# A change to a kernel

A Trainium2 kernel in raw Bass. Each change is traced through the code before it is run; then its result is given, and at the end why.

## The inputs

From the reference program:

~~~python
kernel_name = 'mk_gnn_preln_d4_gnn_r32_09e8a2'
~~~

The reference program's inputs, by name, type and shape:

~~~text
x: float32 [50000, 64]
src: int32 [50000]
dst: int32 [50000]
edge_attr_4: float32 [50000, 4]
edge_attr_5: float32 [50000, 5]
edge_weight: float32 [50000]
L0_gnn_W_lin: float32 [64, 128]
L0_gnn_b_lin: float32 [128]
L0_gnn_W_edge: float32 [5, 128]
L0_gnn_b_edge: float32 [128]
L0_gnn_att: float32 [1, 2, 128]
L0_gnn_bias: float32 [64]
L1_gnn_WM: float32 [4, 128, 64]
L1_gnn_bM: float32 [4, 64]
L1_gnn_WU: float32 [4, 1216, 64]
L1_gnn_bU: float32 [4, 64]
L1_gnn_gamma_t: float32 [4, 64]
L1_gnn_beta_t: float32 [4, 64]
L1_gnn_Wmix: float32 [4, 64, 64]
L1_gnn_bmix: float32 [4, 64]
L1_gnn_gamma_o: float32 [4, 64]
L1_gnn_beta_o: float32 [4, 64]
L2_gnn_W1: float32 [64, 64]
L2_gnn_W2: float32 [64, 64]
L3_gnn_weight: float32 [64, 64]
L3_gnn_bias: float32 [64]
~~~

## The kernel

This version passes the check below. Parts that the changes do not touch are left out, as marked.

~~~python
import numpy as np
import concourse.bass as bass
import concourse.mybir as mybir
from concourse.alu_op_type import AluOpType as ALU
from contextlib import ExitStack
F32 = mybir.dt.float32
BF16 = mybir.dt.bfloat16
I32 = mybir.dt.int32
ACT = mybir.ActivationFunctionType
AX = mybir.AxisListType
P = 128
N = 50000
E = 50000
D = 64
LAYERS = 4
TILES = 392
ROWS = TILES * P
HALF = TILES // 2
COLS = HALF * P
TB = 4
STEPS = TILES // TB
EB = TB * P
PAIRS = TB // 2
DPAIRS = 7
DSTEPS = HALF // DPAIRS
DC = DPAIRS * P
DM = DC // 2
PAD_KEY = ROWS - 1
# ... lines 29 to 34 left out
NSCALE = 1.0 / float(np.sqrt(N))
S0W = 130
PAYW = 8
# ... lines 38 to 44 left out
    def __init__(self, eng, sem, base=0, per=None):
        self.eng, self.sem, self.base, self.per, self.n = eng, sem, base, per, 0
# ... lines 47 to 93 left out
def gather(pool, out, table, index):
    return pool.indirect_dma_start(out=out, out_offset=None, in_=table,
                                   in_offset=bass.IndirectOffsetOnAxis(ap=index, axis=0))
def passed(eng, sems):
    eng.sem_inc(sems("passed"), 1)
def node_rows(table, g, q, n=PAIRS):
    return table.rearrange("(g q p) d -> g p q d", g=2, p=P)[g][:, bass.ds(q, n), :]
def program(nc, io, out):
    with ExitStack() as ctx:
        sems = Sems(nc)
# ... lines 104 to 106 left out
        def sb(name, shape, dt=F32):
            return ctx.enter_context(nc.sbuf_tensor(name, shape, dt))
        K = {}
# ... lines 110 to 130 left out
        K["ident"] = sb("ident", [P, P])
        K["fold"] = sb("fold", [P, P])
        K["dst_src"] = sb("dst_src", [P, TILES], I32)
# ... lines 134 to 152 left out
        with nc.sbuf_tensor("U", [P, COLS], F32) as U:
            K["U"] = U
# ... lines 155 to 159 left out
        with PhaseSems(nc, "end_", sems) as own:
            pna_end(nc, K, own)
        sum_edges(nc, K, sems, 0, K["table1"], "dst")
        with PhaseSems(nc, "hid_", sems) as own:
            conv_hidden(nc, K, own)
        sum_edges(nc, K, sems, 1, K["table2"], "dst")
        with PhaseSems(nc, "cou_", sems) as own:
            conv_out(nc, K, own)
        sum_edges(nc, K, sems, 2, K["table3"], "src")
# ... lines 169 to 183 stand in the diff
def start(nc, K, sems):
    io = K["io"]
    with nc.Block() as block:
        @block.sync
        def _(sp):
            sp.dma_start(K["ident"][:], io["consts"][:, 0:P]).then_inc(sems("const_in"), 16)
            sp.dma_start(K["fold"][:], io["consts"][:, P:2 * P]).then_inc(sems("const_in"), 16)
            sp.dma_start(K["dst_src"][:], io["src_cols"]).then_inc(sems("const_in"), 16)
            for name in ("att_scan", "pna_scan", "sum_scan"):
                table = K[name][ROWS:ROWS + 1, :]
                sp.dma_start(table, io["zeros"][:, 0:table.shape[1]]).then_inc(sems("const_in"), 16)
            sp.wait_ge(sems("const_in"), 96)
class Turn:
    def __init__(self, rep, i, at, steps=STEPS):
        self.rep, self.i, self.at, self.steps, self.h = rep, i, at, steps, at % 2
        self.s = i * 2 + at
    def n(self, k=1):
        return self.rep * (self.steps * k) + self.i * (2 * k) + (self.at + 1) * k
    def slot(self, k=16):
        return self.rep * (self.steps // 2 * k) + self.i * k + (self.at // 2 + 1) * k
def pipeline(eng, sem, parts, rep=0, steps=STEPS, peel=0):
    total = steps * sum(k for _, _, k in parts)
    lag = max([peel] + [l for l, _, _ in parts])
    turns = (steps - lag) // 2
    per_turn = 2 * sum(k for _, _, k in parts)
    link = Link(eng, sem, rep * total)
    def time(t, i=0, inside=False):
        for l, part, k in parts:
            if inside or 0 <= t - l < steps:
                before = link.n
                turn = Turn(rep, i, t - l, steps)
                turn.first = not inside and t - l < 2
                part(turn, link)
                assert link.n == before + k, (part, link.n - before, k)
    for t in range(lag):
        time(t)
    done = link.n
    with eng.Fori(0, turns) as i:
        link.base, link.n = rep * total + done + i * per_turn, 0
        time(lag, i, True)
        time(lag + 1, i, True)
    link.base, link.n = rep * total, done + turns * per_turn
    for t in range(lag + 2 * turns, steps + lag):
        time(t)
def sort_edges(nc, K, sems):
    io = K["io"]
    nblk = SORTF // P
    with ExitStack() as ctx:
        sb = lambda n, s, dt=F32: ctx.enter_context(nc.sbuf_tensor("sort_" + n, s, dt))
# ... lines 233 to 239 left out
        index = sb("index", [P, SORTF])
        signs = sb("signs", [P, LEVELS, SORTF])
        buf = [sb("a", [P, SORTF]), sb("b", [P, SORTF])]
        ps = ctx.enter_context(nc.psum_tensor("sort_ps", [P, SORTF], F32))
        ps2 = ctx.enter_context(nc.psum_tensor("sort_ps2", [P, SORTF], F32))
        loaded, turned, to_turn = sems("sort_in"), sems("sort_turned"), sems("sort_to_turn")
        ident = K["ident"]
# ... lines 247 to 347 left out
        sb = lambda n, s, dt=F32: ctx.enter_context(nc.sbuf_tensor("mask_" + n, s, dt))
# ... lines 349 to 351 left out
        both = [sb("both0", [r, 2, EB], BF16), sb("both1", [r, 2, EB], BF16)]
# ... lines 353 to 381 left out
        sb = lambda n, s, dt=F32: ctx.enter_context(nc.sbuf_tensor("deg_" + n, s, dt))
        pb = lambda n: ctx.enter_context(nc.psum_tensor("deg_" + n, [P, 512], F32))
# ... lines 384 to 392 left out
        before, total = pb("before"), pb("total")
# ... lines 394 to 401 left out
        index, got = sb("index", [P, 2, TB], I32), sb("got", [P, 2, TB, PAYW])
        pay_in, packed, put = sems("deg_pay_in"), sems("deg_packed"), sems("deg_put")
        index_in, got_in, stored = sems.pair("deg_index_in"), sems.pair("deg_got"), sems.pair("deg_stored")
# ... lines 405 to 484 left out
                link(V.tensor_scalar(flat(K["amp"]), tot[:], NSCALE / DELTA, None, ALU.mult))
                link(V.tensor_scalar(tot[:], tot[:], 0.5, None, ALU.max))
                link(V.reciprocal(cum[:], tot[:]))
                link(V.scalar_tensor_tensor(flat(K["att"]), cum[:], DELTA * NSCALE, flat(K["has"]), ALU.mult, ALU.mult))
# ... lines 489 to 530 left out
        V = self.nc.vector
# ... lines 532 to 542 left out
        V = self.nc.vector
# ... lines 544 to 548 left out
def per_feature(v, n=TB):
    return v.unsqueeze(1).broadcast_to([P, n, v.shape[1]])
# ... lines 551 to 553 left out
        sb = lambda n, s, dt=F32: ctx.enter_context(nc.sbuf_tensor("att_" + n, s, dt))
        pb = lambda n, s: ctx.enter_context(nc.psum_tensor("att_" + n, s, F32))
        x, h_ = sb("x", [P, 2, PAIRS, 2, D]), sb("h", [P, 2, PAIRS, 2 * D])
        w = sb("w", [P, 4 * D])
        bias, att = sb("bias", [P, 2 * D]), sb("att", [P, 2 * D])
# ... lines 559 to 561 left out
        turn = Turned(nc, sb, pb, sems, "att", 2 * D)
# ... lines 563 to 614 left out
def attention_edges(nc, K, sems):
    io = K["io"]
    with ExitStack() as ctx:
        sb = lambda n, s, dt=F32: ctx.enter_context(nc.sbuf_tensor("ate_" + n, s, dt))
        pb = lambda n, s: ctx.enter_context(nc.psum_tensor("ate_" + n, s, F32))
        w_edge, att, sel = sb("w_edge", [6, 2 * D]), sb("att", [P, 2]), sb("sel", [2, P])
        index = sb("index", [P, 2, TB], I32)
        pay = sb("pay", [P, 2, TB, PAYW])
        mask = sb("mask", [2, 2, 2, EB], BF16)
        got, gots = sb("got", [P, 2, TB, 2 * D]), sb("gots", [P, 2, TB, 2])
# ... lines 625 to 637 left out
        n_ = lambda name: sems("ate_" + name)
        index_in, pay_in, mask_in, got_in, stored = (sems.pair("ate_" + n) for n in
                                                     ("index_in", "pay_in", "mask_in", "got", "stored"))
        with nc.Block() as block:
            @block.sync
            def _(sp):
# ... lines 644 to 646 left out
                def loads(t, link):
                    if not t.first:
                        sp.wait_ge(got_in[t.h], t.slot(32 * TB) - 32 * TB)
                    sp.dma_start(index[:, t.h, :], K["src_src"][:, bass.ds(t.s * TB, TB)]).then_inc(index_in[t.h], 16)
                    sp.wait_ge(n_("pay_turned"), t.n())
                    sp.dma_start(pay[:, t.h].rearrange("p j c -> p (j c)"),
                                 K["pay_sorted"][:, bass.ds(t.s * (TB * PAYW), TB * PAYW)]).then_inc(pay_in[t.h], 16)
                    sp.wait_ge(n_("mask_used"), t.n())
                    for a in range(2):
                        sp.dma_start(mask[a:a + 1, t.h].rearrange("p a f -> p (a f)"),
                                     K["mask_src"][bass.ds(t.s, 1), :]).then_inc(mask_in[t.h], 16)
                pipeline(sp, None, [(0, loads, 0)], peel=2)
            @block.gpsimd
            def _(pool):
# ... lines 661 to 672 stand in the diff
                ident = K["ident"]
                pe.wait_ge(loaded, 48)
                def turn_pay(t, link):
                    pe.wait_ge(pay_in[t.h], t.slot())
                    pe.wait_ge(n_("payT"), t.n())
                    for j in range(TB):
                        last = nc.tensor.transpose(psP[:, j * P:(j + 1) * P], pay[:, t.h, j, :], ident[:])
                    last.then_inc(n_("pay_turned"), 1)
                def turn_back(t, link):
                    pe.wait_ge(n_("num"), t.n() + 2)
                    pe.wait_ge(n_("out"), t.n(2))
                    for j in range(TB):
                        nc.tensor.transpose(psN[:, j, :], num[:, t.h, j * P:(j + 1) * P], ident[:])
                        last = nc.tensor.transpose(psD[:, j, 0:2], den[:, t.h, j * P:(j + 1) * P], ident[0:2, 0:2])
                    last.then_inc(n_("back"), 1)
                def messages(t, link):
# ... lines 689 to 691 left out
                    for j in range(TB):
                        nc.tensor.matmul(psX[:, j * P:(j + 1) * P], got[:, t.h, j, :], ident[:], start=True, stop=False)
                        last = nc.tensor.matmul(psX[:, j * P:(j + 1) * P], w_edge[:], payT[0:6, j * P:(j + 1) * P],
                                                start=False, stop=True)
                    last.then_inc(n_("x_summed"), 1)
                def scores(t, link):
                    pe.wait_ge(n_("xT"), t.n() + 1)
                    pe.wait_ge(n_("score"), t.n())
                    for j in range(TB):
                        nc.tensor.matmul(psS[:, j * P:(j + 1) * P], gots[:, t.h, j, :], ident[:], start=True, stop=False)
                        last = nc.tensor.matmul(psS[:, j * P:(j + 1) * P], att[:], xT[:, t.h, j * P:(j + 1) * P],
                                                start=False, stop=True)
                    last.then_inc(n_("scored"), 1)
# ... lines 705 to 713 left out
            def _(act):
                S = nc.scalar
# ... lines 716 to 724 stand in the diff
                    act.wait_ge(n_("back"), t.n() + 2)
                    act.wait_ge(stored[t.h], t.slot())
                    S.copy(out[:, t.h, :, 0:2 * D], psN[:]).then_inc(n_("out"), 1)
                    S.copy(out[:, t.h, :, 2 * D:S0W], psD[:, :, 0:2]).then_inc(n_("out"), 1)
                    act.wait_ge(n_("out"), t.n(2) + 2)
                    act.dma_start(K["att_scan"][0:ROWS, :].rearrange("(t p) c -> p t c", p=P)[:, bass.ds(t.s * TB, TB), :],
                                  out[:, t.h]).then_inc(stored[t.h], 16)
                def exponents(t, link):
                    act.wait_ge(n_("diff"), t.n())
                    act.wait_ge(n_("p_spread"), t.n())
                    S.activation(p[:], diff[:], ACT.Exp).then_inc(n_("p"), 1)
                    act.wait_ge(n_("down"), t.n())
                    S.activation(r0[:], down[:], ACT.Exp).then_inc(n_("r0"), 1)
# ... lines 738 to 782 left out
    def __init__(self, nc, sb, pb, sems, name, width=D):
        self.nc, self.width = nc, width
        self.hT = sb(name + "_hT", [P, 2, PAIRS * P])
        self.psT = pb(name + "_psT", [P, 2, 512])
        self.psR = pb(name + "_psR", [P, 2, max(512, TB * width)])
        self.ready, self.turned, self.copied, self.multiplied, self.used = (
            sems(name + "_" + n) for n in ("ready", "turned", "copied", "multiplied", "used"))
# ... lines 790 to 818 left out
def store_rows(act, table, rows, q, sem, pairs=PAIRS):
    for g in range(2):
        act.dma_start(node_rows(table, g, q, pairs), rows.rearrange("p (k g) c -> p k g c", g=2)[:, :, g, :]).then_inc(sem, 16)
def attention_nodes(nc, K, sems):
    io = K["io"]
    with ExitStack() as ctx:
        sb = lambda n, s, dt=F32: ctx.enter_context(nc.sbuf_tensor("atn_" + n, s, dt))
        pb = lambda n, s: ctx.enter_context(nc.psum_tensor("atn_" + n, s, F32))
        index, got = sb("index", [P, 2, TB], I32), sb("got", [P, 2, TB, S0W])
        x, x1, h_ = sb("x", [P, 2, PAIRS, 2, D]), sb("x1", [P, 2, TB, D]), sb("h", [P, 2, PAIRS, 2 * D])
        half_has, dens = sb("half_has", [P, HALF, 2]), sb("dens", [P, TB, 2])
        heads, both = sb("heads", [P, TB, 2, D]), sb("both", [P, TB, D])
# ... lines 831 to 834 left out
        loaded, x_in, got_in = sems("atn_in"), sems.pair("atn_x_in"), sems.pair("atn_got")
        x1_stored, hT_stored, rows_stored = sems.pair("atn_x1_stored"), sems.pair("atn_hT_stored"), sems.pair("atn_rows_stored")
        x1_ready, used = sems("atn_x1_ready"), sems("atn_got_used")
        with nc.Block() as block:
# ... lines 839 to 884 left out
            def _(act):
# ... lines 886 to 894 left out
                def keep_rows(t, link):
                    act.wait_ge(turn.multiplied, t.n() + 2)
                    act.wait_ge(rows_stored[t.h], t.slot(32))
                    nc.scalar.copy(rows[:, t.h], turn.product(t.h)).then_inc(turn.used, 1)
                    act.wait_ge(turn.used, t.n() + 2)
                    store_rows(act, K["msg_table"], rows[:, t.h], t.s * PAIRS, rows_stored[t.h])
# ... lines 901 to 903 left out
            def _(pe):
                pe.wait_ge(loaded, 32)
                pipeline(pe, None, [(1, lambda t, link: turn.turn(pe, t, h_, K["ident"]), 0),
                                    (2, lambda t, link: turn.multiply(pe, t, w), 0)])
        stores_done(nc, sems, [(x1_stored, 32), (hT_stored, 16), (rows_stored, 32)], 0)
def pna_edges(nc, K, sems, rep):
    with ExitStack() as ctx:
# ... lines 911 to 916 stand in the diff
        psS, psM = pb("psS", [P, 2, EB]), pb("psM", [P, 2, EB])
        psB = pb("psB", [P, 2, TB, 2 * D])
        n_ = lambda name: sems("pne_" + name)
        index_in, mask_in, got_in, stored = (sems.pair("pne_" + n) for n in ("index_in", "mask_in", "got", "stored"))
        ident = K["ident"]
        with nc.Block() as block:
            @block.sync
            def _(sp):
                def loads(t, link):
                    if not t.first:
                        sp.wait_ge(got_in[t.h], t.slot(16 * TB) - 16 * TB)
                    sp.dma_start(index[:, t.h, :], K["dst_src"][:, bass.ds(t.s * TB, TB)]).then_inc(index_in[t.h], 16)
                    sp.wait_ge(n_("scanned"), t.n())
                    sp.dma_start(mask[:, t.h].rearrange("p a f -> p (a f)"),
                                 K["mask_dst"][bass.ds(t.s, 1), :].broadcast_to([P, 2 * EB])).then_inc(mask_in[t.h], 16)
                pipeline(sp, None, [(0, loads, 0)], rep, peel=2)
            @block.gpsimd
# ... lines 934 to 949 stand in the diff
                        last = nc.tensor.transpose(psM[:, t.h, j * P:(j + 1) * P], z[:, t.h, j, D:3 * D], ident[:])
                    last.then_inc(n_("turned"), 1)
                def turn_back(t, link):
                    pe.wait_ge(n_("scanned"), t.n() + 2)
                    for b, scans in enumerate((sums, tops)):
                        pe.wait_ge(n_("copied"), t.n(2) + (b - 1))
                        for j in range(TB):
                            last = nc.tensor.transpose(psB[:, b, j, :], scans[:, t.h, j * P:(j + 1) * P], ident[:])
                        last.then_inc(n_("back"), 1)
                pipeline(pe, None, [(0, turn, 0), (1, turn_back, 0)], rep)
            @block.scalar
            def _(act):
                S = nc.scalar
# ... lines 963 to 969 stand in the diff
                        act.wait_ge(n_("back"), t.n(2) + (b - 1))
                        S.copy(out[:, t.h, :, b * 2 * D:(b + 1) * 2 * D], psB[:, b]).then_inc(n_("copied"), 1)
                    act.wait_ge(n_("copied"), t.n(2) + 2)
                    act.dma_start(K["pna_scan"][0:ROWS, :].rearrange("(t p) c -> p t c", p=P)[:, bass.ds(t.s * TB, TB), :],
# ... lines 974 to 976 left out
            def _(dve):
                V = nc.vector
                first = Link(dve, sems("pne_first"), rep * 2)
                first(V.memset(sums[:], 0.0))
                first(V.memset(tops[:], 0.0))
# ... lines 982 to 988 stand in the diff
                    V.tensor_tensor_scan(sums[:, t.h, :], mask[:, t.h, 0, :], psS[:, t.h, :], sums[:, 1 - t.h, EB - 1:EB],
                                         ALU.mult, ALU.add)
# ... lines 991 to 995 left out
def stores_done(nc, sems, which, rep, steps=STEPS):
    with nc.Block() as block:
        @block.sync
        def _(sp):
# ... lines 1000 to 1002 left out
            passed(sp, sems)
def pna_nodes(nc, K, sems, rep):
    io = K["io"]
    W = 3 * D
    with ExitStack() as ctx:
        sb = lambda n, s, dt=F32: ctx.enter_context(nc.sbuf_tensor("pnn_" + n, s, dt))
        pb = lambda n, s: ctx.enter_context(nc.psum_tensor("pnn_" + n, s, F32))
        index, got = sb("index", [P, 2, TB], I32), sb("got", [P, 2, TB, 4 * D])
        hT, hT2 = sb("hT", [P, 2, PAIRS * P]), sb("hT2", [P, 2, PAIRS * P])
        w_bot, w_own, w_agg = sb("w_bot", [P, 2 * D]), sb("w_own", [P, 2 * D]), sb("w_agg", [P, 3, W])
        bM, bU, tiny = sb("bM", [P, D]), sb("bU", [P, 1]), sb("tiny", [P, 1])
        mq, m2 = sb("mq", [P, TB, 2 * D]), sb("m2", [P, TB, D])
        base = sb("base", [P, TB, D])
# ... lines 1016 to 1023 stand in the diff
        agg_of = lambda t, a: agg[:, t.h, :, a * D:(a + 1) * D]
        with nc.Block() as block:
            @block.sync
            def _(sp):
                lay = lambda a: a[bass.ds(rep, 1)].rearrange("o p c -> p (o c)")
                sp.dma_start(w_bot[:], lay(io["w_bot"])).then_inc(loaded, 16)
                sp.dma_start(w_own[:], lay(io["w_own"])).then_inc(loaded, 16)
                sp.dma_start(w_agg[:].rearrange("p c w -> p (c w)"), lay(io["w_agg"])).then_inc(loaded, 16)
                sp.dma_start(bM[:], lay(io["bM"])).then_inc(loaded, 16)
                sp.dma_start(bU[:], lay(io["bU"])).then_inc(loaded, 16)
                def loads(t, link):
                    index_loads(nc, sp, K, sems, "pnn", t, index[:].rearrange("p h (k g) -> p h k g", g=2), "end_dst", t.s)
                    sp.wait_ge(n_("own"), t.n())
                    sp.dma_start(hT[:, t.h], K["hT"][:, bass.ds(t.s * (PAIRS * P), PAIRS * P)]).then_inc(hT_in[t.h], 16)
# ... lines 1038 to 1047 left out
            def _(dve):
# ... lines 1049 to 1052 left out
                first(V.tensor_scalar(bU[:], bU[:], NSCALE, None, ALU.mult))
                V.sem_inc(n_("scaled"), 1)
                passed(dve, sems)
                def own(t, name, w=D):
                    return K[name][:, bass.ds(t.s * PAIRS, PAIRS), :].rearrange("p k g -> p (k g)").unsqueeze(2).broadcast_to([P, TB, w])
                def aggregate(t, link):
                    dve.wait_ge(got_in[t.h], t.slot(16 * TB))
                    dve.wait_ge(n_("agg_turned"), t.n(3))
                    link(V.tensor_tensor(mq[:], got[:, t.h, :, 0:2 * D], own(t, "inv", 2 * D), ALU.mult))
                    link(V.tensor_tensor(m2[:], mq[:, :, D:2 * D], mq[:, :, D:2 * D], ALU.mult))
# ... lines 1063 to 1069 stand in the diff
                    V.tensor_tensor(agg_of(t, 1), got[:, t.h, :, 2 * D:3 * D], base[:], ALU.add)
                    V.tensor_tensor(agg_of(t, 2), base[:], got[:, t.h, :, 3 * D:4 * D], ALU.subtract)
                    link(V.tensor_tensor(agg_of(t, 5), agg_of(t, 0), own(t, "deg"), ALU.mult))
                    V.sem_inc(n_("agg"), 1)
                    V.sem_inc(n_("got_used"), 1)
# ... lines 1075 to 1083 stand in the diff
                pipeline(dve, n_("link"), [(3, combine, 4), (0, aggregate, 7)], rep)
            @block.scalar
            def _(act):
                nc.scalar.preload_act_table(ACT.Sqrt)
                act.wait_ge(n_("scaled"), rep + 1)
                passed(act, sems)
                def root(t, link):
                    act.wait_ge(n_("var"), t.n())
                    nc.scalar.activation(agg_of(t, 3), agg_of(t, 4), ACT.Sqrt, bias=tiny[:]).then_inc(n_("std"), 1)
                def copy_agg(t, link):
# ... lines 1094 to 1100 stand in the diff
                    nc.scalar.activation(U[:, bass.ds(t.s * (PAIRS * P), PAIRS * P)], psU[:, 0:PAIRS * P],
                                         ACT.Identity, bias=bU[:]).then_inc(n_("u_kept"), 1)
                pipeline(act, None, [(0, root, 0), (1, copy_agg, 0), (4, keep_u, 0)], rep)
            @block.tensor
            def _(pe):
                pe.wait_ge(loaded, rep * 80 + 80)
                passed(pe, sems)
                def multiply_own(t, link):
# ... lines 1109 to 1124 stand in the diff
                    pe.wait_ge(hT2_in[t.h], t.slot())
                    pe.wait_ge(n_("product_used"), t.n())
# ... lines 1127 to 1136 stand in the diff
                    pe.wait_ge(n_("u"), t.n())
                    pe.wait_ge(n_("u_kept"), t.n())
                    for k in range(PAIRS):
                        last = nc.tensor.transpose(psU[:, k * P:(k + 1) * P], u2[:, t.h, k, :], ident[:])
                    last.then_inc(n_("u_turned"), 1)
                pipeline(pe, None, [(0, multiply_own, 0), (1, turn_agg, 0), (2, multiply, 0), (4, turn_u, 0)], rep)
def feature_stats(nc, K, sems, rep, name, sb, pb, gamma, beta):
    U = K["U"]
# ... lines 1145 to 1149 left out
    psF = pb("psF", [P, 512])
# ... lines 1151 to 1205 left out
    io, U = K["io"], K["U"]
    with ExitStack() as ctx:
        sb = lambda n, s, dt=F32: ctx.enter_context(nc.sbuf_tensor("mix_" + n, s, dt))
        pb = lambda n, s: ctx.enter_context(nc.psum_tensor("mix_" + n, s, F32))
# ... lines 1210 to 1212 left out
        hT, y, z = sb("hT", [P, 2, DC]), sb("y", [P, 2, DC]), sb("z", [P, 2, DC])
        psM, psB = pb("psM", [P, 2, 2, 512]), pb("psB", [P, 512])
        n_ = lambda name: sems("mix_" + name)
# ... lines 1216 to 1268 left out
    io, U = K["io"], K["U"]
    with ExitStack() as ctx:
        sb = lambda n, s, dt=F32: ctx.enter_context(nc.sbuf_tensor("pno_" + n, s, dt))
        pb = lambda n, s: ctx.enter_context(nc.psum_tensor("pno_" + n, s, F32))
# ... lines 1273 to 1275 left out
        hT, y, hn = sb("hT", [P, 2, DC]), sb("y", [P, DC]), sb("hn", [P, 2, DC])
        rows = sb("msg_rows", [P, 2, 2 * DPAIRS, D])
        psR = pb("psR", [P, 2, 2, 512])
        n_ = lambda name: sems("pno_" + name)
# ... lines 1280 to 1328 left out
def pna_end(nc, K, sems):
    C = PAIRS * P
    with ExitStack() as ctx:
        sb = lambda n, s, dt=F32: ctx.enter_context(nc.sbuf_tensor("end_" + n, s, dt))
        pb = lambda n, s: ctx.enter_context(nc.psum_tensor("end_" + n, s, F32))
        hT, x1, x2 = sb("hT", [P, 2, C]), sb("x1", [P, 2, PAIRS, 2, D]), sb("x2", [P, 2, TB, D])
        hn, rows = sb("hn", [P, TB, D]), sb("rows", [P, 2, TB, D])
        psT = pb("psT", [P, 2, 512])
        norm = Norm(nc, sb, sems, "end_norm")
        n_ = lambda name: sems("end_" + name)
        x_in = sems.pair("end_x_in")
        x2_stored, rows_stored = sems.pair("end_x2_stored"), sems.pair("end_rows_stored")
        with nc.Block() as block:
# ... lines 1342 to 1350 left out
            def _(pe):
                def turn(t, link):
                    pe.wait_ge(x_in[t.h], t.slot(48))
                    pe.wait_ge(n_("summed"), t.n())
                    for k in range(PAIRS):
                        last = nc.tensor.transpose(psT[:, t.h, k * P:(k + 1) * P], hT[:, t.h, k * P:(k + 1) * P], K["ident"][:])
# ... lines 1357 to 1389 left out
def own_nodes(K, name, t):
    return K[name][:, bass.ds(t.s * PAIRS, PAIRS), :].rearrange("p k g -> p (k g)")
def sum_edges(nc, K, sems, rep, table, order):
    by_src = order == "src"
    with ExitStack() as ctx:
# ... lines 1395 to 1401 stand in the diff
        n_ = lambda name: sems("sum_" + name)
        index_in, mask_in, got_in, stored = (sems.pair("sum_" + n) for n in ("index_in", "mask_in", "got", "stored"))
# ... lines 1404 to 1418 stand in the diff
            @block.gpsimd
# ... lines 1420 to 1430 stand in the diff
                def turn(t, link):
                    if by_src:
                        pe.wait_ge(n_("weighted"), t.n() - rep * STEPS + 2)
                    else:
                        pe.wait_ge(got_in[t.h], t.slot(16 * TB))
                    pe.wait_ge(n_("scanned"), t.n())
                    passed(pe, sems)
                    for j in range(TB):
                        last = nc.tensor.transpose(psS[:, t.h, j * P:(j + 1) * P], (z if by_src else got)[:, t.h, j, :], K["ident"][:])
                    last.then_inc(n_("turned"), 1)
                def turn_back(t, link):
                    pe.wait_ge(n_("scanned"), t.n() + 2)
                    pe.wait_ge(n_("copied"), t.n())
                    passed(pe, sems)
                    for j in range(TB):
                        last = nc.tensor.transpose(psB[:, t.h, j * D:(j + 1) * D], sums[:, t.h, j * P:(j + 1) * P], K["ident"][0:D, 0:D])
                    last.then_inc(n_("back"), 1)
                pipeline(pe, None, [(0, turn, 0), (1, turn_back, 0)], rep)
            @block.vector
            def _(dve):
# ... lines 1451 to 1461 stand in the diff
                    dve.wait_ge(mask_in[t.h], t.slot())
                    link(V.tensor_tensor_scan(sums[:, t.h, :], mask[:, t.h, :], psS[:, t.h, :], sums[:, 1 - t.h, EB - 1:EB], ALU.mult, ALU.add))
                    V.sem_inc(n_("scanned"), 1)
                pipeline(dve, n_("link"), ([(0, weigh, 0)] if by_src else []) + [(1, scan, 1)], rep)
            @block.scalar
            def _(act):
                nc.scalar.preload_act_table(ACT.Square)
                def store(t, link):
                    act.wait_ge(n_("back"), t.n())
                    act.wait_ge(stored[t.h], t.slot())
                    nc.scalar.copy(out[:, t.h], psB[:, t.h, 0:TB * D].rearrange("p (j d) -> p j d", d=D)).then_inc(n_("copied"), 1)
                    act.wait_ge(n_("copied"), t.n() + 2)
                    act.dma_start(K["sum_scan"][0:ROWS, :].rearrange("(t p) c -> p t c", p=P)[:, bass.ds(t.s * TB, TB), :],
# ... lines 1475 to 1477 left out
def conv_hidden(nc, K, sems):
    io = K["io"]
    with ExitStack() as ctx:
        sb = lambda n, s, dt=F32: ctx.enter_context(nc.sbuf_tensor("hid_" + n, s, dt))
        pb = lambda n, s: ctx.enter_context(nc.psum_tensor("hid_" + n, s, F32))
        index, got = sb("index", [P, 2, TB], I32), sb("got", [P, 2, TB, D])
        y, w, rows = sb("y", [P, 2, PAIRS, 2 * D]), sb("w", [P, 2 * D]), sb("rows", [P, 2, TB, D])
        turn = Turned(nc, sb, pb, sems, "hid")
        n_ = lambda name: sems("hid_" + name)
        got_in, stored, loaded = sems.pair("hid_got"), sems.pair("hid_stored"), n_("in")
        with nc.Block() as block:
            @block.sync
            def _(sp):
                sp.dma_start(w[:], io["w1"]).then_inc(loaded, 16)
                def loads(t, link):
# ... lines 1493 to 1531 left out
def conv_out(nc, K, sems):
    io = K["io"]
    with ExitStack() as ctx:
        sb = lambda n, s, dt=F32: ctx.enter_context(nc.sbuf_tensor("cou_" + n, s, dt))
        pb = lambda n, s: ctx.enter_context(nc.psum_tensor("cou_" + n, s, F32))
        index, got = sb("index", [P, 2, TB], I32), sb("got", [P, 2, TB, D])
# ... lines 1538 to 1540 left out
        turn = Turned(nc, sb, pb, sems, "cou")
        turn3 = Turned(nc, sb, pb, sems, "cou_three")
        norm = Norm(nc, sb, sems, "cou_norm")
        n_ = lambda name: sems("cou_" + name)
        got_in, loaded, x_in = sems.pair("cou_got"), n_("in"), sems.pair("cou_x_in")
        x3_stored, rows_stored = sems.pair("cou_x3_stored"), sems.pair("cou_rows_stored")
        with nc.Block() as block:
            @block.sync
            def _(sp):
                sp.dma_start(w[:], io["w2"]).then_inc(loaded, 16)
# ... lines 1551 to 1560 stand in the diff
                    for h in range(2):
                        gathers(nc, pool, sems, "cou", Turn(0, i, h), got, K["sum_scan"],
                                index[:, h].rearrange("p (n o) -> p n o", o=1))
            @block.tensor
            def _(pe):
                pe.wait_ge(loaded, 32)
                pipeline(pe, None, [(0, lambda t, link: turn.turn(pe, t, y, K["ident"]), 0),
                                    (1, lambda t, link: turn.multiply(pe, t, w), 0),
                                    (3, lambda t, link: turn3.turn(pe, t, hn, K["ident"]), 0),
# ... lines 1570 to 1618 left out
        sb = lambda n, s, dt=F32: ctx.enter_context(nc.sbuf_tensor("fin_" + n, s, dt))
        index, got = sb("index", [P, 2, TB], I32), sb("got", [P, 2, TB, D])
        bias, x3, y = sb("bias", [P, D]), sb("x3", [P, 2, PAIRS, 2, D]), sb("y", [P, 2, TB, D])
        n_ = lambda name: sems("fin_" + name)
        got_in, stored, loaded, x_in = sems.pair("fin_got"), sems.pair("fin_stored"), n_("in"), sems.pair("fin_x_in")
# ... lines 1624 to 1674 left out
    dst = np.concatenate([g["dst"], np.full(pad, PAD_KEY, np.int32)])
# ... lines 1676 to 1712 left out
    agg = g["L1_gnn_WU"][:, D:].reshape(LAYERS, 3, 3, P, D)
# ... lines 1714 to 1723 left out
def kernel(**inputs):
# ... lines 1725 to 1728 left out
    io = {k[3:]: nc.dram_tensor(k, a.shape, mybir.dt.from_np(a.dtype), kind="ExternalInput").ap() for k, a in arrays.items()}
# ... lines 1730 to 1733 left out
~~~

## The check

Each version is built for the chip and then run in the instruction-level simulator with its race detector on. The run must end, and the outputs must be finite and agree with the reference within bounds. A version can fail by a data race, a semaphore race, a deadlock, NaN or inf, wrong values, a read of memory that it has not written, or a refusal by the build. The simulator fills memory that was never written with NaN and refuses most reads of bytes that still belong to an earlier tile. The race detector takes semaphore waits and drains, with what follows from them, as order. Queue order serves between TensorE's matmuls and transposes, except in the row-tile case below; on another engine it does not order a compute instruction's write after an earlier compute instruction's read, whatever the distance. It also counts as data races, when nothing orders them, two engines on one PSUM bank and 32-partition quadrant, reads included; two matmuls from different row tiles of one tiling mode into one bank and quadrant; and two Pool instructions in which different Q7 cores both read or both write the same 16 partitions, the cores being counted from each operand's start partition. A wait on an engine's compute instruction covers its earlier compute instructions. Most reads of SBUF or PSUM bytes last written under another tensor's name are refused, padding included.

## Change 1, to the kernel above

~~~diff
--- before.py
+++ after.py
@@ -169,15 +169,15 @@
         with PhaseSems(nc, "fin_", sems) as own:
             last_nodes(nc, K, own)
 FREE_TWO = ("att_x_used", "att_turned", "att_copied", "att_multiplied", "att_used",
-            "ate_pay_turned", "ate_mask_used", "ate_scored", "ate_back", "ate_num", "ate_px", "ate_out",
+            "ate_pay_turned", "ate_mask_used", "ate_scored", "ate_x_summed", "ate_back", "ate_num", "ate_px", "ate_out",
             "atn_got_used", "atn_turned", "atn_copied", "atn_multiplied", "atn_used",
-            "pne_turned", "pne_scanned", "pne_copied", "pnn_got_used", "pnn_multiplied", "pnn_own", "mix_mixed", "mix_biased",
+            "pne_turned", "pne_negated", "pne_scanned", "pne_copied", "pnn_got_used", "pnn_multiplied", "pnn_own", "mix_mixed", "mix_biased",
             "pno_made", "pno_multiplied", "end_summed", "sum_turned", "sum_weighted", "sum_scanned", "sum_copied",
             "hid_got_used", "hid_turned", "hid_copied", "hid_multiplied", "hid_used",
             "cou_got_used", "cou_summed", "cou_turned", "cou_copied", "cou_multiplied", "cou_used",
             "cou_three_turned", "cou_three_copied", "cou_three_multiplied", "cou_three_used", "fin_got_used")
-FREE_ONE = {"pno_rows": 4, "ate_payT": 1, "ate_xT": 1, "ate_x_summed": 1, "ate_score": 1, "ate_score_used": 1, "ate_p_spread": 1,
-            "ate_r_spread": 1, "pnn_own_used": 2, "pnn_product_used": 1, "pnn_u_kept": 1, "pnn_aggT": 3, "pnn_agg_turned": 6, "pnn_u_turned": 2}
+FREE_ONE = {"pne_got_copied": 4, "pno_rows": 4, "ate_payT": 1, "ate_xT": 1, "ate_score": 1, "ate_score_used": 1, "ate_p_spread": 1,
+            "ate_r_spread": 1, "pnn_own_used": 1, "pnn_product_used": 2, "pnn_u_kept": 1, "pnn_aggT": 3, "pnn_agg_turned": 6, "pnn_u_turned": 2}
 FREE_DMA = {"deg_stored": 16, "att_stored": 64, "ate_stored": 16, "atn_x1_stored": 32, "atn_hT_stored": 16, "atn_rows_stored": 32, "pne_stored": 16,
             "pno_hn_stored": 16, "pno_rows_stored": 32, "end_x2_stored": 32, "end_rows_stored": 32, "sum_stored": 16, "hid_stored": 32, "cou_x3_stored": 32, "cou_rows_stored": 32,
             "fin_stored": 32}
@@ -661,12 +661,15 @@
                 def gather_rows(t, link):
                     pool.wait_ge(index_in[t.h], t.slot())
                     pool.wait_ge(pay_in[t.h], t.slot())
+                    pool.wait_ge(n_("x_summed"), t.n())
+                    passed(pool, sems)
+                    for j in range(TB):
+                        gather(pool, got[:, t.h, j, :], K["att_table"],
+                               pay[:, t.h, j, PAYW - 1:PAYW].bitcast(I32)).then_inc(got_in[t.h], 16)
                     pool.wait_ge(n_("scored"), t.n())
                     passed(pool, sems)
                     for j in range(TB):
                         gather(pool, gots[:, t.h, j, :], K["att_src"], index[:, t.h, j:j + 1]).then_inc(got_in[t.h], 16)
-                        gather(pool, got[:, t.h, j, :], K["att_table"],
-                               pay[:, t.h, j, PAYW - 1:PAYW].bitcast(I32)).then_inc(got_in[t.h], 16)
                 pipeline(pool, None, [(0, gather_rows, 0)])
             @block.tensor
             def _(pe):
@@ -716,9 +719,9 @@
                 S.preload_act_table(ACT.Exp)
                 def copy_messages(t, link):
                     act.wait_ge(n_("pay_turned"), t.n() + 2)
-                    act.wait_ge(n_("x_summed"), t.n())
+                    act.wait_ge(n_("x_summed"), t.n() + 1)
                     S.copy(payT[:], psP[:]).then_inc(n_("payT"), 1)
-                    act.wait_ge(n_("x_summed"), t.n() + 1)
+                    act.wait_ge(n_("x_summed"), t.n() + 2)
                     act.wait_ge(n_("px"), t.n())
                     S.copy(xT[:, t.h, :], psX[:]).then_inc(n_("xT"), 1)
                 def store(t, link):
@@ -911,6 +914,7 @@
         sb = lambda n, s, dt=F32: ctx.enter_context(nc.sbuf_tensor("pne_" + n, s, dt))
         pb = lambda n, s: ctx.enter_context(nc.psum_tensor("pne_" + n, s, F32))
         index, mask = sb("index", [P, 2, TB], I32), sb("mask", [P, 2, 2, EB], BF16)
+        got = sb("got", [P, 2, TB, D])
         z = sb("z", [P, 2, TB, 3 * D])
         sums, tops = sb("sums", [P, 2, EB]), sb("tops", [P, 2, EB])
         out = sb("out", [P, 2, TB, 4 * D])
@@ -934,16 +938,17 @@
             def _(pool):
                 def gathers_a(t, link):
                     pool.wait_ge(index_in[t.h], t.slot())
-                    pool.wait_ge(n_("turned"), t.n())
+                    pool.wait_ge(n_("got_copied"), t.n(2))
+                    pool.wait_ge(n_("negated"), t.n())
                     passed(pool, sems)
                     for j in range(TB):
-                        gather(pool, z[:, t.h, j, D:2 * D], K["msg_table"], index[:, t.h, j:j + 1]).then_inc(got_in[t.h], 16)
+                        gather(pool, got[:, t.h, j, :], K["msg_table"], index[:, t.h, j:j + 1]).then_inc(got_in[t.h], 16)
                 pipeline(pool, None, [(0, gathers_a, 0)], rep)
             @block.tensor
             def _(pe):
                 def turn(t, link):
-                    pe.wait_ge(n_("squared"), t.n())
-                    pe.wait_ge(n_("negated"), t.n())
+                    pe.wait_ge(n_("got_copied"), t.n(2) + 4)
+                    pe.wait_ge(n_("negated"), t.n() + 2)
                     pe.wait_ge(n_("scanned"), t.n())
                     for j in range(TB):
                         nc.tensor.transpose(psS[:, t.h, j * P:(j + 1) * P], z[:, t.h, j, 0:2 * D], ident[:])
@@ -963,7 +968,9 @@
                 S.preload_act_table(ACT.Square)
                 def square(t, link):
                     act.wait_ge(got_in[t.h], t.slot(16 * TB))
-                    S.activation(z[:, t.h, :, 0:D], z[:, t.h, :, D:2 * D], ACT.Square).then_inc(n_("squared"), 1)
+                    act.wait_ge(n_("turned"), t.n())
+                    S.activation(z[:, t.h, :, 0:D], got[:, t.h], ACT.Square).then_inc(n_("got_copied"), 1)
+                    S.copy(z[:, t.h, :, D:2 * D], got[:, t.h]).then_inc(n_("got_copied"), 1)
                 def store(t, link):
                     act.wait_ge(stored[t.h], t.slot())
                     for b in range(2):
@@ -982,7 +989,8 @@
                 passed(dve, sems)
                 def negate(t, link):
                     dve.wait_ge(got_in[t.h], t.slot(16 * TB))
-                    V.tensor_scalar(z[:, t.h, :, 2 * D:3 * D], z[:, t.h, :, D:2 * D], -1.0, None, ALU.mult).then_inc(n_("negated"), 1)
+                    dve.wait_ge(n_("turned"), t.n())
+                    V.tensor_scalar(z[:, t.h, :, 2 * D:3 * D], got[:, t.h], -1.0, None, ALU.mult).then_inc(n_("negated"), 1)
                 def scan(t, link):
                     dve.wait_ge(n_("turned"), t.n() + 2)
                     dve.wait_ge(mask_in[t.h], t.slot())
@@ -1016,8 +1024,9 @@
         agg = sb("agg", [P, 2, TB, 6 * D])
         aggT = sb("aggT", [P, 2, 3, TB * P])
         u0, u1, u2 = sb("u0", [P, TB, D]), sb("u1", [P, TB, D]), sb("u2", [P, 2, PAIRS, 2 * D])
-        psO, psT = pb("psO", [P, 2, 512]), pb("psT", [P, 3, 512])
-        psH, psU = pb("psH", [P, TB, 256]), pb("psU", [P, 512])
+        psO, psU = pb("psO", [P, 512]), pb("psU", [P, 512])
+        psT = pb("psT", [P, 2, 512])
+        psH = pb("psH", [P, 2, TB, 256])
         n_ = lambda name: sems("pnn_" + name)
         loaded, got_in, hT_in, hT2_in = n_("in"), sems.pair("pnn_got"), sems.pair("pnn_hT_in"), sems.pair("pnn_hT2_in")
         ident, U = K["ident"], K["U"]
@@ -1063,7 +1072,7 @@
                     link(V.tensor_tensor(m2[:], mq[:, :, 0:D], m2[:], ALU.subtract))
                     V.tensor_scalar(agg_of(t, 4), m2[:], 0.0, None, ALU.max).then_inc(n_("var"), 1)
                     dve.wait_ge(n_("own"), t.n() + 2)
-                    link(V.tensor_tensor(base[:], psO[:, t.h, 0:TB * D].rearrange("p (n d) -> p n d", d=D), per_feature(bM[:]), ALU.add))
+                    link(V.tensor_tensor(base[:], psO[:, 0:TB * D].rearrange("p (n d) -> p n d", d=D), per_feature(bM[:]), ALU.add))
                     V.sem_inc(n_("own_used"), 1)
                     link(V.tensor_tensor(base[:], base[:], own(t, "has"), ALU.mult))
                     link(V.tensor_tensor(agg_of(t, 0), mq[:, :, D:2 * D], base[:], ALU.add))
@@ -1075,9 +1084,9 @@
                 def combine(t, link):
                     dve.wait_ge(n_("multiplied"), t.n() + 2)
                     dve.wait_ge(n_("u_turned"), t.n())
-                    link(V.tensor_tensor(u1[:], psH[:, :, D:2 * D], own(t, "amp"), ALU.mult))
-                    link(V.scalar_tensor_tensor(u0[:], psH[:, :, 0:D], NSCALE, u1[:], ALU.mult, ALU.add))
-                    link(V.tensor_tensor(u1[:], psH[:, :, 2 * D:3 * D], own(t, "att"), ALU.mult))
+                    link(V.tensor_tensor(u1[:], psH[:, t.h, :, D:2 * D], own(t, "amp"), ALU.mult))
+                    link(V.scalar_tensor_tensor(u0[:], psH[:, t.h, :, 0:D], NSCALE, u1[:], ALU.mult, ALU.add))
+                    link(V.tensor_tensor(u1[:], psH[:, t.h, :, 2 * D:3 * D], own(t, "att"), ALU.mult))
                     V.sem_inc(n_("product_used"), 1)
                     link(V.tensor_tensor(u2[:, t.h].rearrange("p k (g d) -> p (k g) d", g=2), u0[:], u1[:], ALU.add))
                     V.sem_inc(n_("u"), 1)
@@ -1094,7 +1103,7 @@
                     act.wait_ge(n_("multiplied"), t.n())
                     for c in range(3):
                         act.wait_ge(n_("agg_turned"), t.n(3) + (c + 4))
-                        nc.scalar.copy(aggT[:, t.h, c, :], psT[:, c, :]).then_inc(n_("aggT"), 1)
+                        nc.scalar.copy(aggT[:, t.h, c, :], psT[:, (t.h + c) % 2, :]).then_inc(n_("aggT"), 1)
                 def keep_u(t, link):
                     act.wait_ge(n_("u_turned"), t.n() + 2)
                     passed(act, sems)
@@ -1109,16 +1118,16 @@
                     pe.wait_ge(hT_in[t.h], t.slot())
                     pe.wait_ge(n_("own_used"), t.n())
                     for k in range(PAIRS):
-                        last = nc.tensor.matmul(psO[:, t.h, k * 2 * D:(k + 1) * 2 * D], hT[:, t.h, k * P:(k + 1) * P], w_bot[:],
+                        last = nc.tensor.matmul(psO[:, k * 2 * D:(k + 1) * 2 * D], hT[:, t.h, k * P:(k + 1) * P], w_bot[:],
                                                 start=True, stop=True)
                     last.then_inc(n_("own"), 1)
                 def turn_agg(t, link):
                     pe.wait_ge(n_("agg"), t.n())
                     pe.wait_ge(n_("std"), t.n())
                     for c in range(3):
-                        pe.wait_ge(n_("aggT"), t.n(3) + (c - 2))
+                        pe.wait_ge(n_("aggT"), t.n(3) + (c - 1))
                         for n in range(TB):
-                            last = nc.tensor.transpose(psT[:, c, n * P:(n + 1) * P], agg[:, t.h, n, c * P:(c + 1) * P], ident[:])
+                            last = nc.tensor.transpose(psT[:, (t.h + c) % 2, n * P:(n + 1) * P], agg[:, t.h, n, c * P:(c + 1) * P], ident[:])
                         last.then_inc(n_("agg_turned"), 1)
                 def multiply(t, link):
                     pe.wait_ge(n_("aggT"), t.n(3) + 3)
@@ -1127,10 +1136,10 @@
                     for n in range(TB):
                         k, g = n // 2, n % 2
                         for c in range(3):
-                            last = nc.tensor.matmul(psH[:, n, 0:W], aggT[:, t.h, c, n * P:(n + 1) * P], w_agg[:, c, :],
+                            last = nc.tensor.matmul(psH[:, t.h, n, 0:W], aggT[:, t.h, c, n * P:(n + 1) * P], w_agg[:, c, :],
                                                     start=(c == 0), stop=(c == 2))
                             if c == 0:
-                                nc.tensor.matmul(psH[:, n, 0:D], hT2[:, t.h, k * P:(k + 1) * P], w_own[:, g * D:(g + 1) * D],
+                                nc.tensor.matmul(psH[:, t.h, n, 0:D], hT2[:, t.h, k * P:(k + 1) * P], w_own[:, g * D:(g + 1) * D],
                                                  start=False, stop=False)
                     last.then_inc(n_("multiplied"), 1)
                 def turn_u(t, link):
@@ -1395,7 +1404,9 @@
         sb = lambda n, s, dt=F32: ctx.enter_context(nc.sbuf_tensor("sum%d_" % rep + n, s, dt))
         pb = lambda n, s: ctx.enter_context(nc.psum_tensor("sum%d_" % rep + n, s, F32))
         index, mask = sb("index", [P, 2, TB], I32), sb("mask", [D, 2, EB], BF16)
-        pay = sb("pay", [P, 2, TB, PAYW])
+        pay = sb("pay", [P, TILES, PAYW]) if by_src else None
+        dst = sb("dst", [P, TILES], I32) if by_src else None
+        index_table = dst if by_src else K["dst_src"]
         got, z, sums = sb("got", [P, 2, TB, D]), sb("z", [P, 2, TB, D]), sb("sums", [D, 2, EB])
         out = sb("out", [P, 2, TB, D])
         psS, psB = pb("psS", [D, 2, EB]), pb("psB", [P, 2, 512])
@@ -1404,15 +1415,13 @@
         with nc.Block() as block:
             @block.sync
             def _(sp):
+                if by_src:
+                    sp.dma_start(pay[:].rearrange("p t c -> p (t c)"), K["pay_sorted"]).then_inc(n_("pay_in"), 16)
+                    sp.wait_ge(n_("split"), 1)
                 def loads(t, link):
                     if not t.first:
                         sp.wait_ge(got_in[t.h], t.slot(16 * TB) - 16 * TB)
-                    if by_src:
-                        sp.wait_ge(n_("weighted"), t.n() - rep * STEPS)
-                        sp.dma_start(pay[:, t.h].rearrange("p j c -> p (j c)"),
-                                     K["pay_sorted"][:, bass.ds(t.s * (TB * PAYW), TB * PAYW)]).then_inc(index_in[t.h], 16)
-                    else:
-                        sp.dma_start(index[:, t.h, :], K["dst_src"][:, bass.ds(t.s * TB, TB)]).then_inc(index_in[t.h], 16)
+                    sp.dma_start(index[:, t.h, :], index_table[:, bass.ds(t.s * TB, TB)]).then_inc(index_in[t.h], 16)
                     sp.wait_ge(n_("scanned"), t.n())
                     sp.dma_start(mask[:, t.h], K["mask_" + order][bass.ds(t.s, 1), 0:EB].broadcast_to([D, EB])).then_inc(mask_in[t.h], 16)
                 pipeline(sp, None, [(0, loads, 0)], rep, peel=2)
@@ -1420,11 +1429,13 @@
             def _(pool):
                 def gather_rows(t, link):
                     pool.wait_ge(index_in[t.h], t.slot())
-                    pool.wait_ge(n_("turned"), t.n())
+                    if by_src:
+                        pool.wait_ge(n_("weighted"), t.n() - rep * STEPS)
+                    else:
+                        pool.wait_ge(n_("turned"), t.n())
                     passed(pool, sems)
                     for j in range(TB):
-                        at = pay[:, t.h, j, PAYW - 1:PAYW].bitcast(I32) if by_src else index[:, t.h, j:j + 1]
-                        gather(pool, got[:, t.h, j, :], table, at).then_inc(got_in[t.h], 16)
+                        gather(pool, got[:, t.h, j, :], table, index[:, t.h, j:j + 1]).then_inc(got_in[t.h], 16)
                 pipeline(pool, None, [(0, gather_rows, 0)], rep)
             @block.tensor
             def _(pe):
@@ -1451,11 +1462,14 @@
                 V = nc.vector
                 first = Link(dve, n_("first"), rep)
                 first(V.memset(sums[:], 0.0))
+                if by_src:
+                    dve.wait_ge(n_("pay_in"), 16)
+                    V.tensor_copy(dst[:], pay[:, :, PAYW - 1].bitcast(I32)).then_inc(n_("split"), 1)
                 passed(dve, sems)
                 def weigh(t, link):
                     dve.wait_ge(got_in[t.h], t.slot(16 * TB))
                     dve.wait_ge(n_("turned"), t.n())
-                    V.tensor_tensor(z[:, t.h], got[:, t.h], pay[:, t.h, :, PAYW - 2:PAYW - 1].broadcast_to([P, TB, D]),
+                    V.tensor_tensor(z[:, t.h], got[:, t.h], pay[:, bass.ds(t.s * TB, TB), PAYW - 2:PAYW - 1].broadcast_to([P, TB, D]),
                                     ALU.mult).then_inc(n_("weighted"), 1)
                 def scan(t, link):
                     dve.wait_ge(n_("turned"), t.n() + 2)
@@ -1551,10 +1565,11 @@
                 sp.dma_start(w3[:], io["w3"]).then_inc(loaded, 16)
                 def loads(t, link):
                     index_loads(nc, sp, K, sems, "cou", t, index[:].rearrange("p h (k g) -> p h k g", g=2), "end_dst", t.s)
+                def load_x2(t, link):
                     sp.wait_ge(n_("summed"), t.n())
                     for g in range(2):
                         sp.dma_start(x2[:, t.h, :, g, :], node_rows(K["x2"], g, t.s * PAIRS)).then_inc(x_in[t.h], 16)
-                pipeline(sp, None, [(0, loads, 0)], peel=2)
+                pipeline(sp, None, [(0, loads, 0), (2, load_x2, 0)], peel=2)
             @block.gpsimd
             def _(pool):
                 with pool.Fori(0, STEPS // 2) as i:
~~~

### Trace

1. Hunks in order.
 - FREE tables: `ate_x_summed` starts at 2 instead of 1; `pne_negated` starts at 2; `pne_got_copied` starts at 4; `pnn_own_used` goes 2 to 1; `pnn_product_used` goes 1 to 2.
 - attention_edges: the `got` gathers wait on `x_summed`, the `gots` gathers on `scored`; two ACT waits grow by 1.
 - pna_edges: new SBUF `got`; the gather lands there, ACT squares and copies into `z`, DVE negates into `z`.
 - pna_nodes: `psO` has one bank, `psT` two, `psH` two halves; indices follow.
 - sum_edges by source: all of `pay` is loaded, `dst` is split out, and the `index` DMA reads `dst`.
 - conv_out: `load_x2` becomes its own part at lag 2.

2. `x_summed`. `t.n()` is turn+1. With start 2, `wait_ge(n_("x_summed"), t.n())` asks for turn-1 completed messages, so turn t-2 has finished reading `got[:, t.h]`. At turns 0 and 1 it passes at once; at turn 40 it needs 41 = 2+39, hence turns 0..38. ACT's `t.n() + 1` asks for all earlier turns before `payT` is rewritten, and `t.n() + 2` asks for this turn before `psX` is read. Both equal the old meanings. `gots` is read in `scores`, covered by `scored`. Each slot still gets 8 increments of 16, matching `32 * TB` = 128 in `loads`. The waits of `messages` are left out, but the total they can count is unchanged.

3. pna_edges, who frees `got`? `got_copied` rises by 2 a turn from 4. The pool wait `t.n(2)` = 2t+2 needs t-1 completed turns, and `negated` at `t.n()` needs the same from DVE. Both readers of turn t-2 are done before the half is overwritten. PE waits `t.n(2) + 4` = 2t+6, meaning both ACT writes of turn t, and `negated` at t+3, meaning DVE's write. ACT and DVE both wait `turned` at `t.n()` before writing `z[:, t.h]`, so PE has read turn t-2. Across reps 196 increments match `rep * (98 * 2)`.

4. Could the new `turned` waits close a cycle? Square(t) and negate(t) need turned(t-2), which needs negate(t-2), square(t-2) and scanned(t-4); each belongs to an earlier turn. The order of parts on ACT and DVE is left out and does not change. `got` columns 0:D are fully written by the four gathers before the reads. The ACT copy and square are SBUF to SBUF, and the Trainium skill lists copy among functions present in every table set.

5. PSUM in pna_nodes: `psO` 2 KiB, `psU` 2 KiB, `psT` 4 KiB, `psH` 2*4*256*4 = 8 KiB, in all 16 KiB or eight banks. The old sum was 2+3+2+1 banks, also eight.

6. `psO` with one bank: `own_used` starts at 1, so `t.n()` requires t reads done, turns 0..t-1. DVE increments after the linked read as before. PE therefore writes the bank only after DVE has left it. Does it lock up? multiply_own(t) needs aggregate(t-1), which needs own(t-1), agg_turned(t-3) and, ahead of it on DVE, combine(t-4). PE did turn_agg(t-3) at time t-2 and multiply(t-4) at time t-2. All lie earlier on PE.

7. `psT` with two banks: number the transposes g = 3t+c. Bank `(t.h + c) % 2` is the parity of g, because h is the parity of t. `aggT` starts at 3; PE waits 3t+3+c-1, so g-1 copies are done, namely 0..g-2. At t=0, c=0 asks 2 and c=1 asks 3, both met by the start value; c=2 asks 4, one copy. Bank 0 is then free. At t=1, c=0 is g=3, bank 1, needing copies 0 and 1. At the rep's last turn, t=97, c=2, g=293, copies through 291 are asked, and 294 per rep keeps the parity. ACT waits `t.n(3) + (c + 4)`, or g+7 against start 6: transpose g is complete.

8. The tighter wait might deadlock: turn_agg(t), c=2, needs copy(t,0). On ACT that follows root(t+1) at time t+1 and keep_u(t-4) at time t. root(t+1) needs `var` of aggregate(t+1), which needs agg_turned(t-1), issued by PE at time t, and combine(t-2) ahead of it, needing multiplied(t-2), also PE time t. keep_u(t-4) needs turn_u(t-4), PE time t. turn_agg(t) sits at PE time t+1, after all of these. Copy(t,0) needs multiplied(t-2) too. The cycle does not form.

9. `psH[:, t.h]`: `product_used` at start 2 asks that combine(t-2) has read that half; combine waits `multiplied` at t+3 against start 2, this turn. Each half covers two whole banks, and each holds n pairs. The start flag of the second n clears the bank's bits, as the Trainium skill's PSUM page states, but the first n has finished its c=2 by then. DVE reading one half and PE writing the other touch different banks. All three `psH` reads precede `product_used`.

10. sum_edges by source: SP loads `pay`, 392*8*4 = 12544 bytes a partition, then DVE waits `pay_in` at 16, copies column 7 as int32 into `dst` and raises `split`, on which SP waits. No cycle: the load is issued before the SP wait. Node numbers stay below 50176; the Trainium skill says Vector integers are exact below 2^24. `index` is then filled from `dst`, 16 per turn as before.

11. The removed `weighted` wait on SP protected `pay`, which is no longer rewritten. Pool now waits `weighted` at t+1 against start 2, so weigh(t-2) has read `got`. The offset `rep * STEPS` fits, since only rep 2 weighs. `index` reuse is held by `got_in`. weigh's row slice `t.s * TB` reads columns under `pay`'s own name, after DVE's `pay_in` wait. The previous-rep counts of `index_in` agree for both orders.

12. conv_out: `load_x2` at time T handles turn T-2. With lag 2 and 48 loop turns, times 98 and 99 load turns 96 and 97; none is lost. It waits `summed` for turn T-4, still a two-slot rule. Index loads no longer queue behind that wait. loads(T) needs only gather(T-2), resting on much earlier `got_used`, so a late x2 is not starved by the printed waits.

13. The riskiest new access is PE's overwrite of a `psT` bank while ACT copies, closed by `pe.wait_ge(n_("aggT"), t.n(3) + (c - 1))`. The `got` reuse in pna_edges is closed by `got_copied` and `negated`. No fault was found in the printed lines; hidden waits and two extra semaphores leave a small doubt. The forecast is that the check is passed.

Verdict before the run: it passes the check (chance of passing: 87 in 100).

### Result

The version passed the check.

## Why change 1 passed

A near version failed with a data race:

~~~text
PsumBankConflict: PSUM bank conflict (core 0): DVE READ(pnn_psOU) and the earlier PE WRITE(pnn_psOU) both use PSUM bank 0, partitions 0-31, and nothing orders them: the earlier instruction is PE instruction #6256 and engine DVE is only synchronized with PE instructions through #6226.
Prior Instruction I-5121 :  PE Matmult out=[dt.float32@pnn_psOU_set+384:[[512, 128], [1, 128]]] in=[dt.float32@ident_set:[[128, 128], [1, 128]], dt.float32@pnn_u2_set+128:[[512, 128], [1, 128]]] start_tensor_calc=True stop_tensor_calc=True is_transpose=True tile_size=(128, 128) tile_position=(0, 0)  update:S[pnn_u_turned]++1
[cut]
~~~

From that version to this one:

~~~diff
--- before.py
+++ after.py
@@ -1025,7 +1025,7 @@
         aggT = sb("aggT", [P, 2, 3, TB * P])
         u0, u1, u2 = sb("u0", [P, TB, D]), sb("u1", [P, TB, D]), sb("u2", [P, 2, PAIRS, 2 * D])
-        psOU, psT = pb("psOU", [P, 2, 256]), pb("psT", [P, 3, 512])
+        psO, psU = pb("psO", [P, 512]), pb("psU", [P, 512])
+        psT = pb("psT", [P, 2, 512])
         psH = pb("psH", [P, 2, TB, 256])
-        psO, psU = psOU[:, 0], psOU[:, 1]
         n_ = lambda name: sems("pnn_" + name)
         loaded, got_in, hT_in, hT2_in = n_("in"), sems.pair("pnn_got"), sems.pair("pnn_hT_in"), sems.pair("pnn_hT2_in")
@@ -1073,5 +1073,5 @@
                     V.tensor_scalar(agg_of(t, 4), m2[:], 0.0, None, ALU.max).then_inc(n_("var"), 1)
                     dve.wait_ge(n_("own"), t.n() + 2)
-                    link(V.tensor_tensor(base[:], psO.rearrange("p (n d) -> p n d", d=D), per_feature(bM[:]), ALU.add))
+                    link(V.tensor_tensor(base[:], psO[:, 0:TB * D].rearrange("p (n d) -> p n d", d=D), per_feature(bM[:]), ALU.add))
                     V.sem_inc(n_("own_used"), 1)
                     link(V.tensor_tensor(base[:], base[:], own(t, "has"), ALU.mult))
@@ -1104,9 +1104,9 @@
                     for c in range(3):
                         act.wait_ge(n_("agg_turned"), t.n(3) + (c + 4))
-                        nc.scalar.copy(aggT[:, t.h, c, :], psT[:, c, :]).then_inc(n_("aggT"), 1)
+                        nc.scalar.copy(aggT[:, t.h, c, :], psT[:, (t.h + c) % 2, :]).then_inc(n_("aggT"), 1)
                 def keep_u(t, link):
                     act.wait_ge(n_("u_turned"), t.n() + 2)
                     passed(act, sems)
-                    nc.scalar.activation(U[:, bass.ds(t.s * (PAIRS * P), PAIRS * P)], psU,
+                    nc.scalar.activation(U[:, bass.ds(t.s * (PAIRS * P), PAIRS * P)], psU[:, 0:PAIRS * P],
                                          ACT.Identity, bias=bU[:]).then_inc(n_("u_kept"), 1)
                 pipeline(act, None, [(0, root, 0), (1, copy_agg, 0), (4, keep_u, 0)], rep)
@@ -1126,7 +1126,7 @@
                     pe.wait_ge(n_("std"), t.n())
                     for c in range(3):
-                        pe.wait_ge(n_("aggT"), t.n(3) + (c - 2))
+                        pe.wait_ge(n_("aggT"), t.n(3) + (c - 1))
                         for n in range(TB):
-                            last = nc.tensor.transpose(psT[:, c, n * P:(n + 1) * P], agg[:, t.h, n, c * P:(c + 1) * P], ident[:])
+                            last = nc.tensor.transpose(psT[:, (t.h + c) % 2, n * P:(n + 1) * P], agg[:, t.h, n, c * P:(c + 1) * P], ident[:])
                         last.then_inc(n_("agg_turned"), 1)
                 def multiply(t, link):
~~~

The tightest place is PSUM in `pna_nodes`. The second half of `psH` costs two banks, and the budget is eight. The passing version pays by shrinking `psO` to one bank and `psT` to two: 1 + 1 + 2 + 4 = 8, and `psO, psU = pb("psO", [P, 512]), pb("psU", [P, 512])` keeps a bank for each.

The near version paid differently: `psOU` as `[P, 2, 256]` is 2 KiB, one bank, holding both `psO` and `psU`, with three banks for `psT`. A PE `turn_u` transpose wrote columns 384 onward (in the `psU` half, named in the message with `pnn_u2`) while a DVE instruction read `pnn_psOU`, likely the `base[:]` add, the printed DVE read of `psO`. DVE was synchronized with PE only through #6226; the write was #6256. Disjoint columns do not help: the message and the Trainium skill's PSUM page both count bank and quadrant.

DVE waits `own`, which covers `multiply_own`, not the later `turn_u`. Separate banks make that order unnecessary. Two-bank `psT` is then kept right by `pe.wait_ge(n_("aggT"), t.n(3) + (c - 1))` with `(t.h + c) % 2`: transpose g starts after copy g-2, the last reader of its bank, and copy g-1 uses the other.

On a chip. No chip run of this version is shown, and a pass in the simulator leaves that open.

The trace in hindsight. The forecast was right. Steps 5 to 9 decided it: step 5's bank sum (2+2+4+8 KiB), step 6's `own_used` count and step 7's parity count hold on recount. Step 5 treats the banks only as a space sum and never says why `psO` and `psU` must not share one, which is the near version's fault; step 13 names `psT` as the riskiest access instead.

Step 8's "Copy(t,0) needs multiplied(t-2) too" holds: `multiplied` starts at 2 and `copy_agg` waits `t.n()` = t+1, so t-1 multiplies, the last being multiplied(t-2), is right within a rep. False: step 12, "Index loads no longer queue behind that wait". SP runs its parts in one order, so the index loads of time T+1 still come after the `summed` wait of `load_x2` at time T; the wait is now only on an older turn, which leaves the step's conclusion standing. Step 2 leaned on the left-out waits of `messages`, step 4 on unseen part order; the pass settles both for the simulator.

To carry over. When PSUM is re-budgeted to make room for a double buffer, check that tensors used by different engines at unordered times do not end in one bank, even at disjoint columns, and that each wait matches the new number of banks in rotation.
